# A change to a kernel

A Trainium2 kernel in Tile for eight cores. Each change is traced through the code before it is run; then its result is given, and at the end why.

## The inputs

From the reference program:

~~~python
kernel_name = 'mk_adj_resnorm_d1_adj_r2_11efc2'
_drawn_inputs = setup_float32
def setup_float32(seed: int=0):
    np.random.seed(seed)
    _w = jnp.asarray
    def _rec_inputs():
        import jax
        import jax.numpy as jnp
        _gk = jax.random.key(0)
        x = -0.0005207 + 1.001 * jax.random.normal(jax.random.fold_in(_gk, 1), (4096, 256), jnp.float32)
        _w = (1.0 + jnp.arange(4096, dtype=jnp.float32)) ** (-0.5)
        _w = _w / _w.mean()
        _pij = jnp.clip(0.00195312 * _w[:, None] * _w[None, :], 0.0, 1.0)
        _a = jax.random.uniform(jax.random.fold_in(_gk, 2), (4096, 4096)) < _pij
        _af = _a.astype(jnp.float32)
        adj = _af
        return (x, adj)
    x, adj = _rec_inputs()
    def _L0_gnn_setup():
        import jax, jax.numpy as jnp
        import numpy as np
        N = 2048
        INPUT_DIM = 256
        KEY_DIM = 64
        OUT_DIM = 256
        N_HEADS = 8
        def _xavier_normal(key, shape, gain):
            fan_in, fan_out = (shape[-2], shape[-1])
            std = gain * (2.0 / (fan_in + fan_out)) ** 0.5
            return jax.random.normal(key, shape, dtype=jnp.float32) * std
        key = jax.random.key(0)
        kx, ka, kk, kq, kv, ko = jax.random.split(key, 6)
        gain = 2.0 ** 0.5
        node_matrix = jax.random.normal(kx, (N, INPUT_DIM), dtype=jnp.float32)
        adjacency_matrix = jax.random.randint(ka, (N, N), 0, 2).astype(jnp.float32)
        Wks = _xavier_normal(kk, (N_HEADS, INPUT_DIM, KEY_DIM), gain)
        Wqs = _xavier_normal(kq, (N_HEADS, INPUT_DIM, KEY_DIM), gain)
        Wvs = _xavier_normal(kv, (N_HEADS, INPUT_DIM, KEY_DIM), gain)
        Wo = _xavier_normal(ko, (N_HEADS, KEY_DIM, OUT_DIM), gain)
        return {'node_matrix': node_matrix, 'adjacency_matrix': adjacency_matrix, 'Wks': Wks, 'Wqs': Wqs, 'Wvs': Wvs, 'Wo': Wo}
    _L0_gnn_all = _L0_gnn_setup()
    _L0_gnn_in = {k: v for k, v in _L0_gnn_all.items() if k in ('Wks', 'Wqs', 'Wvs', 'Wo')}
    del _L0_gnn_all
    return {'x': x, 'adj': adj, 'L0_gnn_Wks': _L0_gnn_in['Wks'], 'L0_gnn_Wqs': _L0_gnn_in['Wqs'], 'L0_gnn_Wvs': _L0_gnn_in['Wvs'], 'L0_gnn_Wo': _L0_gnn_in['Wo']}
def setup_float32(seed=0):
    import zlib
    import numpy as np
    out = dict(_drawn_inputs(seed))
    spreads = {}
    factors = {}
    for name, (base, spread) in spreads.items():
        noise = np.random.default_rng([zlib.crc32(name.encode()), seed]).standard_normal(out[name].shape)
        drawn = base * np.exp(spread * noise) if base else spread * noise
        out[name] = jnp.asarray(drawn.astype(out[name].dtype))
    for name, factor in factors.items():
        out[name] = (out[name] * factor).astype(out[name].dtype)
    return out
def setup_inputs():
    return {k: jnp.asarray(v).astype(jnp.bfloat16) for k, v in setup_float32(0).items()}
~~~

## The kernel

This version passes the check below.

~~~python
import ml_dtypes
import numpy as np
import concourse.bass as bass
from concourse import mybir
dt = mybir.dt
ALU = mybir.AluOpType
ACTF = mybir.ActivationFunctionType
AX = mybir.AxisListType
BF, F32, I32, U32 = dt.bfloat16, dt.float32, dt.int32, dt.uint32
BIG = 1.0e16
BLOCKS = ((0, 512, 48), (512, 1024, 40), (1536, 1024, 32), (2560, 1024, 24), (3584, 512, 16))
NCAND = sum(b[2] for b in BLOCKS)
TAKE = (11, 9, 6, 6, 0)
NEAR = (30, 24, 20, 18, 12)
NNEAR = sum(NEAR) - 32
PARTS = ((1, 0, 128), (2, 0, 128), (3, 0, 128), (0, 32, 128), (0, 0, 32))
NREST = NCAND - 32
def input_shard_spec():
    return {}
def groups_of_rows():
    deg = np.minimum(256.0 / np.sqrt(1.0 + 8.0 * np.arange(512)), 256.0) + 1.0
    tot, cnt = np.zeros(32), np.zeros((32, 4), int)
    g, k = np.zeros(512, int), np.zeros(512, int)
    for n in range(512):
        free = [l for l in range(32) if cnt[l, n % 4] < 4]
        l = min(free, key=lambda i: (tot[i] + (16 - cnt[i].sum()) * 5.0, i))
        g[n], k[n] = l, cnt[l].sum()
        cnt[l, n % 4] += 1
        tot[l] += deg[n]
    return g, k
def constants():
    bf = ml_dtypes.bfloat16
    g, k = groups_of_rows()
    n = np.arange(512)
    ind = np.zeros((128, 4, 32), np.float32)
    ind[n % 128, n // 128, g] = 2.0 ** (k + 8)
    p = np.arange(128)
    sel = np.zeros((128, 4, 2, 8, 16), np.float32)
    for t in range(4):
        for lq in range(8):
            for kk in range(16):
                sel[p % 32 == 8 * t + lq, t, kk // 8, lq, kk] = 1
    msk = np.zeros((128, 4, 32), np.float32)
    msk[p, p // 32, :] = 1
    rep = np.zeros((128, 8, 8, 16), np.float32)
    for h in range(8):
        rep[p, p // 16, h, p % 16] = -BIG
    ident = np.eye(128, dtype=np.float32)
    bits = np.zeros((128, NCAND + 33), np.int32)
    o = 0
    om = NCAND + 1
    for (start, _, cap), take in zip(BLOCKS, TAKE):
        bits[:, o : o + cap] = 0x40000000 | start // 512
        bits[:, om : om + take] = start + 8 * (p // 32)[:, None]
        o, om = o + cap, om + take
    bits[:, :NCAND] |= (p // 32 << 3)[:, None]
    bits[:, NCAND] = 1 << (p % 8)
    q = 16 * g + k
    rows = np.zeros((128, 10, 4), np.int32)
    for core in range(8):
        rows[q % 128, core, q // 128] = 8 * n + core
    for i, (t, lo, hi) in enumerate(PARTS):
        here = (q // 128 == t) & (q % 128 >= lo) & (q % 128 < hi)
        rows[q[here] % 128 - lo, 8 + i // 4, i % 4] = n[here]
    iota = np.arange(256).reshape(1, 256).astype(bf)
    places = np.broadcast_to(2.0 ** (np.arange(16, dtype=np.float32) + 8), (128, 16))
    first = np.concatenate([ind.reshape(128, -1).astype(bf), ident.astype(bf), rows.reshape(128, -1).view(bf)], 1)
    rest = np.concatenate([a.reshape(128, -1) for a in (sel, msk, rep, places)], 1).astype(bf)
    return first, rest, bits, iota
def kernel(tc, ins, outs):
    nc = tc.nc
    x, adj = ins["x"], ins["adj"]
    wk, wq, wv, wo = (ins["L0_gnn_" + n] for n in ("Wks", "Wqs", "Wvs", "Wo"))
    out = outs[0]
    c_first, c_rest, c_bits, c_iota = constants()
    d_first = nc.inline_tensor(c_first, name="c_first")
    d_rest = nc.inline_tensor(c_rest, name="c_rest")
    d_bits = nc.inline_tensor(c_bits, name="c_bits")
    d_iota = nc.inline_tensor(c_iota, name="c_iota")
    adj_n = adj[:, :].rearrange("(u p r) m -> r p u m", u=4, r=8)
    out_n = out[:, :].rearrange("(n r) d -> n (r d)", r=8)
    with tc.sbuf_pool(name="per", bufs=1) as per:
        first = per.tile([128, c_first.shape[1]], BF, name="first")
        rest = per.tile([128, c_rest.shape[1]], BF, name="rest")
        bits = per.tile([128, NCAND + 33], I32, name="bits")
        iota = per.tile([1, 256], BF, name="iota")
        nodes_q = per.tile([128, 4], I32, name="nodes_q")
        ones = per.tile([128, 32], BF, name="ones")
        eps = per.tile([128, 1], F32, name="eps")
        A = [per.tile([128, 4, cols], BF, name=f"A{b}") for b, (_, cols, _) in enumerate(BLOCKS)]
        xq = per.tile([128, 4, 256], BF, name="xq")
        GT = per.tile([128, 2, 32, 128], BF, name="GT")
        YT = per.tile([128, 2, 8, 512], BF, name="YT")
        wq_s = per.tile([128, 2, 8, 64], BF, name="wq_s")
        wk_s = per.tile([128, 2, 8, 64], BF, name="wk_s")
        wv_s = per.tile([128, 2, 8, 64], BF, name="wv_s")
        wo_s = per.tile([128, 4, 256], BF, name="wo_s")
        nc.vector.memset(ones[:], 1.0)
        nc.vector.memset(eps[:], 1e-5)
        nc.scalar.dma_start(out=first[:], in_=d_first[:, :])
        nc.scalar.dma_start(out=iota[:], in_=d_iota[:, :])
        pid = nc.partition_id()
        nc.scalar.preload_act_table_set("natural_log_exp_and_others")
        def block(b):
            start, cols, _ = BLOCKS[b]
            return nc.sync.dma_start(out=A[b][:], in_=adj_n[bass.ds(pid, 1), :, :, start : start + cols])
        for b in range(4):
            last = block(b)
        with tc.issue_after(last.ins):
            last = nc.sync.dma_start(out=bits[:], in_=d_bits[:, :])
        def later_loads():
            nc.gpsimd.memset(A[4][0:1, 0, 0:1], 0.0)
            start, cols, _ = BLOCKS[4]
            loads = [(A[4][:], adj_n[bass.ds(pid, 1), :, :, start : start + cols])]
            def weights(w, ws):
                for c in range(2):
                    loads.append((ws[:, c, :, :], w[:, c * 128 : (c + 1) * 128, :].rearrange("h d k -> d h k")))
            weights(wk, wk_s)
            weights(wq, wq_s)
            loads.append((rest[:], d_rest[:, :]))
            weights(wv, wv_s)
            loads.append((wo_s[:], wo[:, :, :].rearrange("(a b) k o -> (b k) a o", b=2)))
            before = last
            for to, of in loads:
                with tc.issue_after(before.ins):
                    before = nc.sync.dma_start(out=to, in_=of)
        ind = first[:, 0:128].rearrange("p (u l) -> p u l", u=4)
        ident = first[:, 128:256]
        rows_i = first[:, 256:336].bitcast(I32).rearrange("p (r t) -> p r t", t=4)
        sel = rest[:, 0:1024].rearrange("p (t h f) -> p t h f", t=4, h=2)
        msk = rest[:, 1024:1152].rearrange("p (s r) -> p s r", s=4)
        rep = rest[:, 1152:2176].rearrange("p (l f) -> p l f", l=8)
        bit = bits[:, NCAND : NCAND + 1]
        rows = first[:, 320:336].bitcast(U32)
        every = [per.tile([hi - lo, 8, 256], BF, name=f"every{i}") for i, (_, lo, hi) in enumerate(PARTS)]
        flags = per.tile([128, 8, 16], BF, name="flags")
        class Tail:
            def __init__(self, i, sb, pp, tag="e", bufs=1):
                t, lo, hi = PARTS[i]
                self.tag, self.bufs = tag, bufs
                self.i, self.t, self.lo, self.n, self.sb, self.pp = i, t, lo, hi - lo, sb, pp
            def heads(self):
                q = 128 * self.t + self.lo
                self.pz = self.pp.tile([128, 4, 128], F32, name="pz", tag=self.tag, bufs=self.bufs)
                for a in range(4):
                    for b in range(2):
                        for c in range(2):
                            nc.tensor.matmul(self.pz[64 * b : 64 * b + 64, a, 0 : self.n], lhsT=wv_s[:, c, 2 * a + b, :], rhs=YT[:, c, 2 * a + b, q : q + self.n], start=c == 0, stop=c == 1)
            def heads_out(self, copy=nc.scalar.copy):
                self.ZT = self.sb.tile([128, 4, 128], BF, name="ZT", bufs=2)
                copy(self.ZT[:, :, 0 : self.n], self.pz[:, :, 0 : self.n])
            def residual(self):
                self.po = self.pp.tile([128, 256], F32, name="po", tag=self.tag, bufs=self.bufs)[0 : self.n, :]
                nc.tensor.matmul(self.po, lhsT=ident[:, self.lo : self.lo + self.n], rhs=xq[:, self.t, :], start=True, stop=False)
            def outputs(self):
                for a in range(4):
                    nc.tensor.matmul(self.po, lhsT=self.ZT[:, a, 0 : self.n], rhs=wo_s[:, a, :], start=False, stop=a == 3)
            def moments(self):
                st = self.sb.tile([128, 6], F32, name="bst", bufs=2)[0 : self.n, :]
                self.mv = self.sb.tile([128, 2], F32, name="mv", bufs=2)[0 : self.n, :]
                nc.vector.bn_stats(out=st, in_=self.po)
                nc.vector.bn_aggr(out=self.mv, in_=st)
            def root(self):
                self.rs = rs = self.sb.tile([128, 2], F32, name="rs", bufs=2)[0 : self.n, :]
                nc.scalar.activation(rs[:, 0:1], self.mv[:, 1:2], ACTF.Ln, bias=eps[0 : self.n, :])
                nc.scalar.activation(rs[:, 1:2], rs[:, 0:1], ACTF.Exp, scale=-0.5)
            def center(self):
                self.ctr = self.sb.tile([128, 256], F32, name="ctr")[0 : self.n, :]
                nc.vector.tensor_scalar(self.ctr, self.po, self.mv[:, 0:1], None, ALU.subtract)
            def scaled(self):
                self.mine = self.sb.tile([128, 256], BF, name="mine", bufs=5)[0 : self.n, :]
                nc.vector.tensor_scalar(self.mine, self.ctr, self.rs[:, 1:2], None, ALU.mult)
            def norm(self):
                self.mine = self.sb.tile([128, 256], BF, name="mine", bufs=5)[0 : self.n, :]
                nc.vector.tensor_scalar(self.mine, self.po, self.mv[:, 0:1], self.rs[:, 1:2], ALU.subtract, ALU.mult)
        def send(t, cc):
            cc.remote_dma_broadcast_einops(every[t.i][:], t.mine, remote_sem=cc.sems[t.i], repeat="R p f -> S p R f")
            cc.wait_inc(cc.sems[t.i], 16, acquire=[every[t.i][:]])
        stores = []
        def store(t):
            one = nc.gpsimd.indirect_dma_start(
                out=out_n, out_offset=bass.IndirectOffsetOnAxis(ap=rows[0 : t.n, t.i : t.i + 1], axis=0), in_=every[t.i][:].rearrange("p r d -> p (r d)"), in_offset=None
            )
            for other in stores:
                tc.declare_no_dep(one.ins, other, reason="the parts hold different rows")
            stores.append(one.ins)
        group = [list(range(8))]
        with tc.sbuf_pool(name="fast", bufs=1) as fs, tc.psum_pool(name="fastp", bufs=2) as pp:
            with tc.collective(replica_groups=group, shared_outs=[flags[:]] + [e[:] for e in every], sems=6) as cc:
                full = attention(tc, x, pid, A, nodes_q, rows_i, xq, GT, YT, wq_s, wk_s, ind, ident, iota, ones, sel, msk, rep, bit, bits, flags, fs, pp, cc, Tail, send, store, later_loads)
        with tc.If(full > 0):
            dense(tc, x, A, GT, YT, ind, rest[:, 2176:2192], ident)
            with tc.sbuf_pool(name="again", bufs=1) as sb, tc.psum_pool(name="againp", bufs=2) as pp:
                parts = [Tail(i, sb, pp) for i in range(len(PARTS))]
                with tc.collective(replica_groups=group, shared_outs=[e[:] for e in every], sems=len(PARTS)) as cc:
                    for t in parts:
                        for stage in (t.heads, t.heads_out, t.residual, t.outputs, t.moments, t.root, t.norm):
                            stage()
                        send(t, cc)
                stores.clear()
                for t in parts:
                    store(t)
def attention(tc, x, pid, A, nodes_q, rows_i, xq, GT, YT, wq_s, wk_s, ind, ident, iota, ones, sel, msk, rep, bit, bits, flags, fs, pp, cc, Tail, send, store, later_loads):
    nc = tc.nc
    ovf = fs.tile([128, 8], F32, name="ovf")
    idxM = fs.tile([128, 3, 32], U32, name="idxM")
    idxS = fs.tile([128, 16], U32, name="idxS")
    B4 = fs.tile([128, 4, 192], BF, name="B4")
    Bh = [fs.tile([128, 128 * m], BF, name=f"Bh{l}") for l, m in enumerate((4, 2))]
    nc.vector.memset(Bh[0][:, 448:512], 1.0)
    nc.vector.memset(Bh[1][:, 128:192], 1.0)
    cand = fs.tile([128, NCAND], F32, name="cand")
    ki = fs.tile([128, NCAND], I32, name="ki")
    km = fs.tile([128, 32], I32, name="km")
    kr = fs.tile([128, NREST], I32, name="kr")
    Ps = [fs.tile([128, 512], BF, name=f"Pp{i}") for i in range(4)]
    for t in Ps:
        nc.vector.memset(t[:, 192:320], 0.0)
    def self_loops(b):
        start, cols, _ = BLOCKS[b]
        for u in range(4):
            lo, hi = max(start, 1024 * u), min(start + cols, 1024 * u + 1024)
            if lo < hi:
                v = A[b][:, u, lo - start : hi - start].rearrange("p (n r) -> p n r", r=8)[:, :, bass.ds(pid, 1)]
                d = slice((lo - 1024 * u) // 8, (hi - 1024 * u) // 8)
                one = nc.vector.tensor_tensor(out=v, in0=v, in1=ident[:, d].unsqueeze(2), op=ALU.max)
        return one
    for b in range(4):
        looped = self_loops(b)
        if b == 1:
            nc.vector.tensor_copy(out=nodes_q[:].unsqueeze(1), in_=rows_i[:, bass.ds(pid, 1), :])
            for t in range(4):
                gathered = nc.gpsimd.indirect_dma_start(out=xq[:, t, :], out_offset=None, in_=x[:, :], in_offset=bass.IndirectOffsetOnAxis(ap=nodes_q[:, t : t + 1].bitcast(U32), axis=0))
            with tc.issue_after(gathered.ins):
                later_loads()
    srcs, keys, offs = [], [], []
    kim = fs.tile([128, 32], I32, name="kim")
    o = om = near = far = 0
    def key(b):
        start, cols, cap = BLOCKS[b]
        n = cols // 4
        pw = pp.tile([128, 256], F32, name="pw", tag="a")
        av = A[b][:].rearrange("p u (a s e) -> p u s e a", s=4, e=8)
        io = iota[:].rearrange("p (e a) -> p e a", e=8)[:, :, 0 : n // 8]
        for s in range(4):
            nc.tensor.matmul(pw[32 * s : 32 * s + 32, 0:n], lhsT=ones[0:1, :], rhs=io, start=True, stop=False, tile_position=(0, 32 * s))
        for u in range(4):
            for s in range(4):
                keyed = nc.tensor.matmul(pw[32 * s : 32 * s + 32, 0:n], lhsT=ind[:, u, :], rhs=av[:, u, s, :, :], start=False, stop=u == 3, tile_position=(0, 32 * s))
        srcs.append(pw[:, 0:n])
        keys.append(fs.tile([128, n], F32, name=f"key{b}"))
        return keyed
    for b in range(4):
        keyed = key(b)
    for b, (_, _, cap) in enumerate(BLOCKS):
        offs.append((o, om, near, far))
        o, om, near, far = o + cap, om + TAKE[b], near + NEAR[b] - TAKE[b], far + cap - NEAR[b]
    def rounds(b, lo, hi):
        o = offs[b][0]
        for r in range(lo, hi):
            m8 = cand[:, o + 8 * r - 8 : o + 8 * r]
            if r:
                nc.vector.match_replace(out=keys[b][:], in_to_replace=m8, in_values=srcs[b], imm_value=-1.0)
                srcs[b] = keys[b][:]
            nc.vector.max(out=cand[:, o + 8 * r : o + 8 * r + 8], in_=srcs[b])
    def take(b, dst, at, lo, hi, copy):
        o = offs[b][0]
        copy(ki[:, o + lo : o + hi], cand[:, o + lo : o + hi])
        nc.vector.scalar_tensor_tensor(dst[:, at : at + hi - lo], ki[:, o + lo : o + hi], 5, bits[:, o + lo : o + hi], ALU.logical_shift_left, ALU.bitwise_or)
    def close(b, copy):
        rounds(b, -(-TAKE[b] // 8), -(-NEAR[b] // 8))
        take(b, kr, offs[b][2], TAKE[b], NEAR[b], copy)
    for b in range(4):
        rounds(b, 0, -(-TAKE[b] // 8))
        o, om = offs[b][0:2]
        (nc.scalar.copy if b < 3 else nc.vector.tensor_copy)(kim[:, om : om + TAKE[b]], cand[:, o : o + TAKE[b]])
        if b < 2:
            close(b, nc.scalar.copy)
    m1 = fs.tile([128, 32], I32, name="m1")
    m2 = fs.tile([128, 32], I32, name="m2")
    nc.vector.tensor_scalar(m1[:], kim[:], 5, 7, ALU.logical_shift_right, ALU.bitwise_and)
    nc.vector.tensor_scalar(m2[:], kim[:], 31, 5, ALU.bitwise_and, ALU.logical_shift_left)
    nc.vector.tensor_tensor(out=m1[:], in0=m1[:], in1=bits[:, NCAND + 1 :], op=ALU.add)
    nc.vector.tensor_tensor(out=m1[:], in0=m1[:], in1=m2[:], op=ALU.add)
    listed = nc.vector.transpose(out=idxM[:, 0, :], in_=m1[:].bitcast(U32))
    with tc.issue_after(looped.ins):
        close(2, nc.vector.tensor_copy)
    with tc.issue_after(listed.ins):
        self_loops(4)
        close(3, nc.vector.tensor_copy)
    with tc.issue_after(keyed.ins):
        key4 = key(4)
    close(4, nc.vector.tensor_copy)
    for b in range(4):
        o, om = offs[b][0:2]
        nc.vector.scalar_tensor_tensor(km[:, om : om + TAKE[b]], kim[:, om : om + TAKE[b]], 5, bits[:, o : o + TAKE[b]], ALU.logical_shift_left, ALU.bitwise_or)
    kn = fs.tile([128, NNEAR], F32, name="kn")
    sq = fs.tile([128, 32], F32, name="sq")
    sp = fs.tile([32, 64], I32, name="sp")
    krf, spf = kr[:].bitcast(F32), sp[:].bitcast(F32)
    src = krf[:, 0:NNEAR]
    for r in range(4):
        nc.vector.max(out=sq[:, 8 * r : 8 * r + 8], in_=src)
        if r < 3:
            nc.vector.match_replace(out=kn[:], in_to_replace=sq[:, 8 * r : 8 * r + 8], in_values=src, imm_value=0.0)
            src = kn[:]
    c3 = fs.tile([32, 4, 24], F32, name="c3")
    for s in range(4):
        nc.vector.tensor_copy(c3[:, s, :], sq[32 * s : 32 * s + 32, 8:32])
    c3v = c3[:].rearrange("p s r -> p (s r)")
    nc.vector.memset(c3v[0:1, :], 0.0)
    for q in range(4):
        nc.vector.max(out=spf[:, 32 + 8 * q : 40 + 8 * q], in_=c3v)
        nc.vector.tensor_copy(spf[:, 8 * q : 8 * q + 8], sq[32 * q : 32 * q + 32, 0:8])
        nc.vector.match_replace(out=c3v, in_to_replace=spf[:, 32 + 8 * q : 40 + 8 * q], in_values=c3v, imm_value=0.0)
    st = fs.tile([32, 2, 32], U32, name="st")
    nodes(nc, fs, sp[:], 32, 64, "s", st[:])
    stv = st[:].rearrange("p a (x y) -> p a x y", y=2)
    for par in range(2):
        for hi in range(2):
            d = 64 * par + 32 * hi
            spilled = nc.vector.tensor_copy(out=idxS[d : d + 32, :], in_=stv[:, hi, :, par])
    def gather(idx, name, bufs):
        t = fs.tile([128, 256], BF, name=name, bufs=bufs)
        nc.gpsimd.indirect_dma_start(out=t[:], out_offset=None, in_=x[:, :], in_offset=bass.IndirectOffsetOnAxis(ap=idx, axis=0))
        return t
    pairs = [4, 5, 6, 7, 8, 9, 10, 11, 12, 13, 14, 15, 1, 2, 3]
    members = {pr: [2 * pr, 2 * pr + 1] for pr in pairs}
    xm, xs = {}, {}
    def main_rows(prs):
        for pr in prs:
            for l in members[pr]:
                xm[l] = gather(idxM[:, 0, l : l + 1], "xm", 30)
    def spill_rows(prs):
        for pr in prs:
            xs[pr] = gather(idxS[:, pr : pr + 1], "xs", 15)
    class Pair:
        def __init__(self, pr):
            self.pr, self.gs = pr, members[pr]
        def gather(self):
            main_rows([self.pr])
            spill_rows([self.pr])
        def rows(self):
            self.pt = pp.tile([128, 2, 3, 128], BF, name="ptx", tag="a")
            for c in range(2):
                for l in self.gs:
                    nc.tensor.transpose(self.pt[:, c, 2 * (l % 2), :], xm[l][:, c * 128 : c * 128 + 128], ident)
                nc.tensor.transpose(self.pt[:, c, 1, :], xs[self.pr][:, c * 128 : c * 128 + 128], ident)
        def rows_out(self, copy=nc.scalar.copy):
            self.XT = fs.tile([128, 2, 3, 128], BF, name="XT", bufs=4)
            copy(self.XT[:], self.pt[:])
        def scores(self):
            XTv = self.XT[:].rearrange("p c b r -> p c (b r)").rearrange("p c (g r) -> p c g r", g=2)
            self.ps = ps = pp.tile([128, 2, 192], F32, name="ps", tag="b")
            for l in self.gs:
                i = l % 2
                nc.tensor.matmul(ps[:, i, :], lhsT=GT[:, 0, l, :], rhs=XTv[:, 0, i, :], start=True, stop=False)
                m, q = (64, 0) if i else (0, 128)
                nc.tensor.matmul(ps[:, i, m : m + 128], lhsT=rep[:, l % 8, :], rhs=B4[:, l // 8, 0:128], start=False, stop=False, skip_group_check=True)
                nc.tensor.matmul(ps[:, i, q : q + 64], lhsT=rep[:, l % 8, :], rhs=B4[:, l // 8, 128:192], start=False, stop=False, skip_group_check=True)
                nc.tensor.matmul(ps[:, i, :], lhsT=GT[:, 1, l, :], rhs=XTv[:, 1, i, :], start=False, stop=True)
        def top(self):
            self.nm = fs.tile([128, 2], F32, name="nm", bufs=4)
            nc.vector.tensor_reduce(out=self.nm[:], in_=self.ps[:], axis=AX.X, op=ALU.max, negate=True)
        def exps(self):
            self.Pw = Ps[self.pr % 4]
            self.P = [self.Pw[:, 0:192], self.Pw[:, 320:512]]
            self.sm = fs.tile([128, 2], F32, name="sm", bufs=4)
            for l in self.gs:
                i = l % 2
                nc.scalar.activation(self.P[i], self.ps[:, i, :], ACTF.Exp, bias=self.nm[:, i : i + 1], accum_out=self.sm[:, i : i + 1])
        def recip(self):
            nc.vector.reciprocal(self.sm[:], self.sm[:])
        def scale(self, copy=nc.vector.tensor_copy):
            P, sm = self.P, self.sm
            for l in self.gs:
                i = l % 2
                if copy == nc.scalar.copy:
                    nc.scalar.mul(P[i], P[i], sm[:, i : i + 1])
                else:
                    nc.vector.tensor_scalar(P[i], P[i], sm[:, i : i + 1], None, ALU.mult)
        def turn(self):
            self.pt = pp.tile([128, 4, 128], BF, name="ptp", tag="c", bufs=1)
            for i in range(4):
                nc.tensor.transpose(self.pt[:, i, :], self.Pw[:, 128 * i : 128 * i + 128], ident)
        def turn_out(self, copy=nc.vector.tensor_copy):
            self.PT = fs.tile([128, 4, 128], BF, name="PT", bufs=3)
            copy(self.PT[:], self.pt[:])
        def sums(self):
            self.py = pp.tile([128, 2, 2, 128], F32, name="py", tag="d", bufs=2)
            for l in self.gs:
                i = l % 2
                for c in range(2):
                    nc.tensor.matmul(self.py[:, i, c, :], lhsT=xm[l][:, c * 128 : c * 128 + 128], rhs=self.PT[:, 3 * i, :], start=True, stop=False)
                    nc.tensor.matmul(self.py[:, i, c, :], lhsT=xs[self.pr][:, c * 128 : c * 128 + 128], rhs=self.PT[:, 1 + i, :], start=False, stop=True)
        def sums_out(self, copy):
            dst = YT[:, :, :, 32 * self.pr + 16 * 0:32 * self.pr + 32].rearrange("p c h (g k) -> p (c h) g k", k=16)
            src = self.py[:].rearrange("p g c (h k) -> p (c h) g k", k=16)
            copy(dst, src)
    class Heavy:
        def __init__(self, l):
            self.l, self.n, self.B, self.XT = l, (4, 2)[l], Bh[l], [None, None]
            self.half = [None, None]
        def gather(self):
            if not self.l:
                spill_rows([0])
            self.xg = [gather(idxM[:, i, self.l : self.l + 1], f"xg{self.l}{i}", 1) for i in range(self.n - 1)] + [xs[0]]
        def rows(self):
            self.pt = pp.tile([128, 2, 4, 128], BF, name="ptx0", tag="a")
            for c in range(2):
                for i in range(self.n):
                    nc.tensor.transpose(self.pt[:, c, i, :], self.xg[i][:, c * 128 : c * 128 + 128], ident)
        def half_rows(self, copy, c):
            self.half[c] = pp.tile([128, 4, 128], BF, name=f"ptx0{c}", tag="a")
            for i in range(self.n):
                nc.tensor.transpose(self.half[c][:, i, :], self.xg[i][:, c * 128 : c * 128 + 128], ident)
        def rows_out(self, copy, c):
            xt = fs.tile([128, 4, 128], BF, name=f"XT{self.l}{c}", bufs=1)
            copy(xt[:, 0 : self.n, :], self.half[c][:, 0 : self.n, :])
            self.XT[c] = xt
        def all_rows_out(self, copy):
            xt = fs.tile([128, 2, 4, 128], BF, name=f"XT{self.l}", bufs=1)
            copy(xt[:, :, 0 : self.n, :], self.pt[:, :, 0 : self.n, :])
            self.XT = [xt[:, 0], xt[:, 1]]
        def scores(self):
            w = 128 * self.n
            self.pw = pp.tile([128, 512], F32, name="ps0", tag="b")
            self.ps = self.pw[:, 0:w]
            for c in range(2):
                nc.tensor.matmul(self.ps, lhsT=GT[:, c, self.l, :], rhs=self.XT[c][:, 0 : self.n, :], start=c == 0, stop=False)
            nc.tensor.matmul(self.ps, lhsT=rep[:, self.l, :], rhs=self.B[:], start=False, stop=True)
        def top(self):
            self.nm = fs.tile([128, 1], F32, name="nm0", bufs=2)
            nc.vector.tensor_reduce(out=self.nm[:], in_=self.ps, axis=AX.X, op=ALU.max, negate=True)
        def exps(self):
            self.sm = fs.tile([128, 1], F32, name="sm0", bufs=2)
            self.Pw = fs.tile([128, 512], BF, name="P0", bufs=2)
            self.P = self.Pw[:, 0 : 128 * self.n]
            nc.scalar.activation(self.P, self.ps, ACTF.Exp, bias=self.nm[:], accum_out=self.sm[:])
        def recip(self):
            nc.vector.reciprocal(self.sm[:], self.sm[:])
        def scale(self, copy):
            if copy == nc.scalar.copy:
                nc.scalar.mul(self.P, self.P, self.sm[:])
            else:
                nc.vector.tensor_scalar(self.P, self.P, self.sm[:], None, ALU.mult)
        def turn(self):
            self.pt = pp.tile([128, 4, 128], BF, name="ptp0", tag="a")
            for i in range(self.n):
                nc.tensor.transpose(self.pt[:, i, :], self.P[:, 128 * i : 128 * i + 128], ident)
        def turn_out(self, copy):
            self.PT = fs.tile([128, 4, 128], BF, name="PT0", bufs=2)
            copy(self.PT[:, 0 : self.n, :], self.pt[:, 0 : self.n, :])
        def sums(self):
            self.py = pp.tile([128, 2, 128], F32, name="py0", tag="d", bufs=2)
            for c in range(2):
                for i in range(self.n):
                    nc.tensor.matmul(self.py[:, c, :], lhsT=self.xg[i][:, c * 128 : c * 128 + 128], rhs=self.PT[:, i, :], start=i == 0, stop=i == self.n - 1)
        def sums_out(self, copy):
            copy(YT[:, :, :, 16 * self.l : 16 * self.l + 16].rearrange("p c h k -> p (c h) k"), self.py[:].rearrange("p c (h k) -> p (c h) k", k=16))
    with tc.issue_after(spilled.ins):
        pb = pp.tile([128, 4, 128], F32, name="pb", tag="c", bufs=1)
        spread(nc, fs, km[:], 128, 32, sel, msk, pb, "m")
        unset(nc, fs, pb[:], bit, B4[:, :, 0:128], [128, 4, 128], "m")
        pb = pp.tile([128, 4, 64], F32, name="pb2", tag="c", bufs=1)
        spread(nc, fs, sp[:], 32, 64, sel, None, pb, "s")
        masked = unset(nc, fs, pb[:], bit, B4[:, :, 128:192], [128, 4, 64], "s")
    wkT = fs.tile([128, 4, 2, 128], BF, name="wkT")
    xqT = fs.tile([128, 2, 512], BF, name="xqT")
    QT = fs.tile([128, 4, 512], BF, name="QT")
    turn = [0]
    def bank(shape, dtype):
        turn[0] += 1
        return pp.tile(shape, dtype, name="pre", tag="bdbde"[turn[0] % 5], bufs=(2, 2, 2, 2, 1)[turn[0] % 5])
    def queries(t):
        pq = bank([128, 4, 128], F32)
        for a in range(4):
            for c in range(2):
                nc.tensor.matmul(pq[:, a, :], lhsT=wq_s[:, c, 2 * a : 2 * a + 2, :].rearrange("p a b -> p (a b)"), rhs=xqT[:, c, 128 * t : 128 * t + 128], start=c == 0, stop=c == 1)
        nc.scalar.mul(QT[:, :, 128 * t : 128 * t + 128], pq[:], 0.125)
    def g_part(t, i, pg):
        c, odd = i // 2, i % 2
        d = 64 * odd
        for j in range(4):
            last = nc.tensor.matmul(pg[:, j, :], lhsT=wkT[d : d + 64, j, c, :], rhs=QT[d : d + 64, j, 128 * t : 128 * t + 128], start=True, stop=True)
        nc.scalar.copy(GT[:, c, 8 * t : 8 * t + 8, :].rearrange("p l (j o k) -> p o j l k", o=2, k=16)[:, odd, :, :, :], pg[:].rearrange("p h (l k) -> p h l k", k=16))
        return last
    def gs(t):
        for i in range(4):
            last = g_part(t, i, bank([128, 4, 128], F32))
        return last
    def g(i):
        g_part((3, 0)[i // 4], i % 4, pp.tile([128, 4, 128], F32, name="pg", tag="e", bufs=1))
    with tc.issue_after(keyed.ins):
        for c in range(2):
            pt = bank([128, 4, 128], BF)
            for a in range(4):
                nc.tensor.transpose(pt[:, a, :], wk_s[:, c, 2 * a : 2 * a + 2, :].rearrange("p a b -> p (a b)"), ident)
            nc.scalar.copy(wkT[:, :, c, :], pt[:])
        for c in range(2):
            pt = bank([128, 4, 128], BF)
            for t in range(4):
                nc.tensor.transpose(pt[:, t, :], xq[:, t, 128 * c : 128 * c + 128], ident)
            nc.scalar.copy(xqT[:, c, :], pt[:].rearrange("p t q -> p (t q)"))
    with tc.issue_after(key4.ins):
        queries(1)
        queries(2)
        gs(1)
        queries(0)
        queries(3)
        gs(2)
        ready = gs(3)
    srt = fs.tile([128, 72], I32, name="srt")
    srtf = srt[:].bitcast(F32)
    flag = fs.tile([128, 16], BF, name="flag")
    kw = fs.tile([128, NREST], F32, name="kw")
    lim = float(np.array([0x40000000 | 1 << 13], np.int32).view(np.float32)[0])
    def lists():
        for r in range(3, 6):
            for b in range(3):
                if -(-NEAR[b] // 8) <= r < BLOCKS[b][2] // 8:
                    rounds(b, r, r + 1)
                    yield
        for b in range(5):
            take(b, kr, NNEAR + offs[b][3], NEAR[b], BLOCKS[b][2], nc.scalar.copy)
        yield
        nc.vector.match_replace(out=kw[:], in_to_replace=sq[:, 0:8], in_values=krf, imm_value=0.0)
        yield
        for r in range(9):
            m8 = srtf[:, 8 * r : 8 * r + 8]
            nc.vector.max(out=m8, in_=kw[:])
            yield
            if r < 8:
                nc.vector.match_replace(out=kw[:], in_to_replace=m8, in_values=kw[:], imm_value=0.0)
                yield
        nodes(nc, fs, srt[:, 0:64], 128, 64, "x", idxM[:, 1:3, :])
        yield
    def masks():
        for l, o in enumerate((384, 192)):
            nc.scalar.copy(Bh[l][:, 0:128], B4[:, 0, 0:128])
            nc.scalar.copy(Bh[l][:, o : o + 64], B4[:, 0, 128:192])
        ws = []
        for i in range(2):
            w = fs.tile([128, 2, 128], BF, name=f"wx{i}")
            wb = fs.tile([128, 2, 32], I32, name=f"wbx{i}")
            ws.append(w)
            for j in range(2):
                nc.vector.tensor_scalar(wb[:, j, :], srt[:, 32 * i : 32 * i + 32], 13 + 8 * j, 255, ALU.logical_shift_right, ALU.bitwise_and)
            yield
            for j in range(2):
                nc.vector.tensor_tensor(out=w[:, j, :].rearrange("p (s r) -> p s r", s=4), in0=wb[:, j, :].unsqueeze(1).to_broadcast([128, 4, 32]), in1=msk, op=ALU.mult)
            yield
        pb = pp.tile([128, 2, 128], F32, name="pb3", tag="c", bufs=1)
        for i in range(2):
            for j in range(2):
                nc.tensor.matmul(pb[:, i, :], lhsT=sel[:, 0, j, :], rhs=ws[i][:, j, :], start=j == 0, stop=j == 1)
        yield
        ua = fs.tile([128, 2, 128], I32, name="uax")
        nc.scalar.copy(ua[:], pb[:])
        yield
        nc.vector.tensor_scalar(ua[:], ua[:], bit, None, ALU.bitwise_and)
        yield
        nc.vector.tensor_scalar(Bh[0][:, 128:384].rearrange("p (a b) -> p a b", a=2), ua[:], 0.0, None, ALU.is_equal)
        yield
    left = fs.tile([128, 4], F32, name="left")
    def overflow():
        nc.vector.memset(ovf[:], 0.0)
        for b in range(4):
            o = offs[b][0] + BLOCKS[b][2]
            nc.vector.tensor_scalar(ovf[:, b : b + 1], cand[:, o - 1 : o], 256.0, None, ALU.is_ge)
            yield
        nc.vector.match_replace(out=keys[4][:], in_to_replace=cand[:, NCAND - 8 :], in_values=keys[4][:], imm_value=-1.0)
        yield
        nc.vector.tensor_reduce(out=left[:, 1:2], in_=krf[:, NNEAR:], axis=AX.X, op=ALU.max)
        nc.vector.tensor_reduce(out=left[:, 0:1], in_=keys[4][:], axis=AX.X, op=ALU.max)
        yield
        nc.vector.match_replace(out=kn[:], in_to_replace=sq[:, 24:32], in_values=kn[:], imm_value=0.0)
        nc.vector.tensor_reduce(out=left[0:32, 3:4], in_=c3v, axis=AX.X, op=ALU.max)
        yield
        nc.vector.tensor_scalar(ovf[:, 4:5], left[:, 0:1], 256.0, None, ALU.is_ge)
        nc.vector.tensor_reduce(out=left[:, 2:3], in_=kn[:], axis=AX.X, op=ALU.max)
        yield
        nc.vector.tensor_scalar(ovf[0:32, 7:8], left[0:32, 3:4], lim, None, ALU.is_ge)
        nc.vector.tensor_tensor(out=left[:, 1:2], in0=left[:, 1:2], in1=left[:, 2:3], op=ALU.max)
        yield
        nc.vector.tensor_scalar(ovf[:, 5:6], srtf[:, 64:65], lim, None, ALU.is_ge)
        nc.vector.tensor_scalar(ovf[:, 6:7], left[:, 1:2], lim, None, ALU.is_ge)
        yield
        nc.vector.memset(flag[:], 0.0)
        for s in range(4):
            nc.vector.memset(ovf[32 * s : 32 * s + 1, 6:7], 0.0)
        yield
        nc.vector.tensor_reduce(out=flag[:, 0:1], in_=ovf[:], axis=AX.X, op=ALU.max)
        yield
    def background():
        yield from lists()
        yield from masks()
        yield from overflow()
    E = mybir.EngineType
    with tc.manual_schedule(engines={E.PE, E.Activation, E.DVE, E.Pool}):
        items = [Pair(pr) for pr in pairs] + [Heavy(0), Heavy(1)]
        parts = [Tail(i, fs, pp) for i in range(3)] + [Tail(3, fs, pp, "b", 2), Tail(4, fs, pp, "a", 2)]
        tails = dict(zip((3, 7, 11, 14, 16), parts))
        n = len(items)
        behind = background()
        def work(count):
            for _ in range(count):
                next(behind, None)
        main_rows(pairs[0:5])
        spill_rows(pairs[0:5])
        ahead = 5
        with tc.issue_after(masked.ins):
            work(3)
        for k in range(-1, 7):
            it = lambda j: items[j] if 0 <= j < n else None
            early = k < 12
            if (j := k + ahead) >= 5 and (a := it(j)):
                a.gather()
            if early and (a := it(k + 1)):
                if k < 0:
                    with tc.issue_after(ready.ins):
                        a.rows()
                else:
                    a.rows()
            if a := it(k):
                a.scores()
            if not early and (a := it(k + 1)):
                a.rows()
            if (t := tails.get(k - 5)):
                t.heads()
            if (t := tails.get(k - 6)):
                t.residual()
                t.outputs()
            if a := it(k - 4):
                a.sums_out(nc.scalar.copy if a.pr % 3 == 0 else nc.vector.tensor_copy)
            if a := it(k):
                a.top()
            if a := it(k - 1):
                a.recip()
            work(1)
            if a := it(k - 1):
                a.scale()
            if a := it(k + 1):
                a.rows_out()
            if a := it(k - 2):
                a.turn()
            if a := it(k - 3):
                a.sums()
            work(1 + (k >= 8))
            if a := it(k):
                a.exps()
            if (t := tails.get(k - 5)):
                t.heads_out()
            if a := it(k - 2):
                a.turn_out()
            if (t := tails.get(k - 7)):
                t.norm()
            if (t := tails.get(k - 6)):
                t.moments()
                t.root()
            work(1 + (k >= 8))
            if 2 <= k < 6:
                g(k + 2)
        for a in items[12:]:
            a.gather()
        stages = dict(T="rows", X="rows_out", S="scores", M="top", E="exps", R="recip", C="scale", U="turn", Q="turn_out", Y="sums", Z="sums_out")
        tail_stages = dict(h="heads", x="residual", o="outputs", z="heads_out", b="moments", r="root", c="center", n="norm")
        order = """
            S7 T8 U5 m1 Z3' Y4 R6 M7 Q5' h1 m2 E7 X8 m3 Y5 Z4 m4 z1' T9 m5 R7 m6 x1 X9' S8 m7 C6 C7' o1 M8 U6 Z5' b1 S9 Q6 E8 T10 g1 m8 M9 U7 Y6 m9 X10 E9 m10 R8
            m11 S10 Q7' C8 R9 Z6' M10 U8 Y7 r1 w1 E10 Q8 T11 C9 Y8 q1 Z7 X11' U9 n1 s1 t1 Q9' S11 w2 R10 h2 w3 C10' Z8 T12 M11 Y9 X12' w4 z2 E11 S12 U10 R11 x2 w5
            C11' M12 T13 E12 o2 X13 w6 Q10' b2 S13 R12 Z9' g2 w7 f C12 U11 M13 Y10 Q11' E13 Z10 T14 U12 X14 Y11 R13 Q12 S14 C13' Z11 r2 M14 U13 q2 Y12 Q13 E14 n2
            s2 t2 Ta15 R14 Tb15 C14' Xa15 h3 Xb15 Z12 T16 S15 X16' z3 U14 M15 Y13 Q14' S16 E15 Z13 Y14 M16 x3 o3 Z14' R15 C15 E16 h4 b3 v1 R16 x4 g3 U15 C16 z4'
            U16 r3 Q15 o4 q3 Q16' n3 Y15 b4 Y16 v2 Z15 x5 Z16' g4 r4 h5 q4 n4 v3 z5' o5 b5 g5 c5 r5 q5 n5 s3 s4 t3 s5 t4 t5
        """
        for word in order.split():
            copy = nc.scalar.copy if word[-1] == "'" else nc.vector.tensor_copy
            a, j = word[0], word[1:].strip("'")
            if word == "f":
                work(100)
                cc.remote_dma_broadcast_einops(flags[:], flag[:], remote_sem=cc.sems[5], repeat="R p f -> S p R f")
                cc.wait_inc(cc.sems[5], 16, acquire=[flags[:]])
            elif word == "v1":
                fr = fs.tile([128, 1], BF, name="fr")
                nc.vector.tensor_reduce(out=fr[:], in_=flags[:, :, 0], axis=AX.X, op=ALU.max)
            elif word == "v2":
                pov = pp.tile([1, 1], F32, name="pov", tag="c", bufs=1)
                nc.tensor.matmul(pov[:], lhsT=fr[:], rhs=ones[:, 0:1], start=True, stop=True)
            elif word == "v3":
                ovi = fs.tile([1, 1], I32, name="ovi")
                nc.vector.tensor_copy(out=ovi[:], in_=pov[:])
            elif a in "mw":
                work(1)
            elif a == "s":
                send(parts[int(j) - 1], cc)
            elif a == "t":
                store(parts[int(j) - 1])
            elif a == "z":
                parts[int(j) - 1].heads_out(copy)
            elif word == "n5":
                parts[4].scaled()
            elif a in tail_stages:
                getattr(parts[int(j) - 1], tail_stages[a])()
            elif j[0] in "ab":
                (items[15].rows_out if a == "X" else items[15].half_rows)(copy, "ab".index(j[0]))
            elif word.startswith("X16"):
                items[16].all_rows_out(copy)
            elif a in "XQZC":
                getattr(items[int(j)], stages[a])(copy)
            elif a in stages:
                getattr(items[int(j)], stages[a])()
    return nc.values_load(ovi[0:1, 0:1], min_val=0, max_val=128)
def nodes(nc, pool, keys, p, n, tag, dst):
    t1 = pool.tile([p, n], I32, name="t1" + tag)
    t2 = pool.tile([p, n], I32, name="t2" + tag)
    t3 = pool.tile([p, n], I32, name="t3" + tag)
    nc.vector.tensor_scalar(t1[:], keys, 7, 9, ALU.bitwise_and, ALU.logical_shift_left)
    nc.vector.tensor_scalar(t2[:], keys, 10, 7, ALU.logical_shift_right, ALU.bitwise_and)
    nc.vector.scalar_tensor_tensor(t3[:], keys, 0x3F8, t2[:], ALU.bitwise_and, ALU.bitwise_or)
    nc.vector.tensor_tensor(out=t1[:], in0=t1[:], in1=t3[:], op=ALU.add)
    nc.vector.transpose(out=dst.rearrange("p a l -> p (a l)"), in_=t1[:].bitcast(U32))
def spread(nc, pool, keys, p, n, sel, msk, dst, tag, ts=(0, 1, 2, 3)):
    wb = pool.tile([p, 2, n], I32, name="wb" + tag, bufs=2)
    nc.vector.tensor_scalar(wb[:, 0, :], keys, 13, 255, ALU.logical_shift_right, ALU.bitwise_and)
    nc.vector.tensor_scalar(wb[:, 1, :], keys, 21, 255, ALU.logical_shift_right, ALU.bitwise_and)
    if msk is None:
        w = pool.tile([p, 2, n], BF, name="w" + tag)
        nc.vector.tensor_copy(out=w[:], in_=wb[:])
    else:
        w = pool.tile([p, 2, 4 * n], BF, name="w" + tag, bufs=2)
        for i in range(2):
            nc.vector.tensor_tensor(
                out=w[:, i, :].rearrange("p (s r) -> p s r", s=4),
                in0=wb[:, i, :].unsqueeze(1).to_broadcast([p, 4, n]),
                in1=msk,
                op=ALU.mult,
            )
    for j, t in enumerate(ts):
        for i in range(2):
            nc.tensor.matmul(dst[:, j, :], lhsT=sel[0:p, t, i, :], rhs=w[:, i, :], start=i == 0, stop=i == 1)
def unset(nc, pool, src, bit, dst, shape, tag):
    a = pool.tile(shape, I32, name="ua" + tag)
    nc.scalar.copy(a[:], src)
    nc.vector.tensor_scalar(a[:], a[:], bit, None, ALU.bitwise_and)
    return nc.vector.tensor_scalar(dst, a[:], 0.0, None, ALU.is_equal)
def dense(tc, x, A, GT, YT, ind, places, ident):
    nc = tc.nc
    with tc.sbuf_pool(name="dn", bufs=1) as dn, tc.psum_pool(name="dnp", bufs=2) as pp:
        X = dn.tile([128, 32, 256], BF, name="X")
        XT = dn.tile([128, 2, 4096], BF, name="dXT")
        nc.sync.dma_start(out=X[:], in_=x[:, :].rearrange("(c p) d -> p c d", p=128))
        perm = dn.tile([128, 4, 512], BF, name="perm")
        nc.vector.tensor_tensor(
            out=perm[:].rearrange("p u (l k) -> p (u l) k", k=16),
            in0=ind.rearrange("p u l -> p (u l)").unsqueeze(2).to_broadcast([128, 128, 16]),
            in1=places.unsqueeze(1).to_broadcast([128, 128, 16]),
            op=ALU.is_equal,
        )
        for a in A:
            nc.vector.tensor_scalar(a[:], a[:], -1.0, None, ALU.add)
        for half in range(2):
            for b in range(8):
                pt = pp.tile([128, 4, 128], BF, name="dpt")
                for i in range(4):
                    nc.tensor.transpose(pt[:, i, :], X[:, 4 * b + i, half * 128 : half * 128 + 128], ident)
                nc.vector.tensor_copy(out=XT[:, half, 512 * b : 512 * b + 512], in_=pt[:].rearrange("p a b -> p (a b)"))
        S = dn.tile([128, 4096], F32, name="dS")
        P = dn.tile([128, 4096], BF, name="dP")
        PT = dn.tile([128, 32, 128], BF, name="dPT")
        R = dn.tile([128, 4, 8, 16], BF, name="dR")
        mx8 = dn.tile([128, 8], F32, name="mx8")
        nm = dn.tile([128, 1], F32, name="dnm")
        sm = dn.tile([128, 1], F32, name="dsm")
        with tc.For_i(0, 32, 1) as l:
            sl = perm[:].rearrange("p u (l k) -> p u l k", k=16)[:, :, bass.ds(l, 1), :]
            for u in range(4):
                nc.vector.tensor_scalar(R[:, u, :, :], sl[:, u, :, :].to_broadcast([128, 8, 16]), BIG, None, ALU.mult)
            for b in range(8):
                a, o = next((A[i], 512 * b - s) for i, (s, w, _) in enumerate(BLOCKS) if s <= 512 * b < s + w)
                ps = pp.tile([128, 512], F32, name="dps")
                for c in range(2):
                    nc.tensor.matmul(ps[:], lhsT=GT[:, c, bass.ds(l, 1), :].rearrange("p a f -> p (a f)"), rhs=XT[:, c, 512 * b : 512 * b + 512], start=c == 0, stop=False)
                for u in range(4):
                    nc.tensor.matmul(ps[:], lhsT=R[:, u, :, :].rearrange("p h k -> p (h k)"), rhs=a[:, u, o : o + 512], start=False, stop=u == 3)
                nc.scalar.copy(S[:, 512 * b : 512 * b + 512], ps[:])
                nc.vector.reduce_max(out=mx8[:, b : b + 1], in_=ps[:], axis=AX.X)
            nc.vector.tensor_reduce(out=nm[:], in_=mx8[:], axis=AX.X, op=ALU.max, negate=True)
            nc.scalar.activation(P[:], S[:], ACTF.Exp, bias=nm[:], accum_out=sm[:])
            nc.vector.reciprocal(sm[:], sm[:])
            nc.vector.tensor_scalar(P[:], P[:], sm[:], None, ALU.mult)
            for b in range(8):
                pt = pp.tile([128, 4, 128], BF, name="dpt")
                for i in range(4):
                    nc.tensor.transpose(pt[:, i, :], P[:, (4 * b + i) * 128 : (4 * b + i + 1) * 128], ident)
                nc.vector.tensor_copy(out=PT[:, 4 * b : 4 * b + 4, :], in_=pt[:])
            py = pp.tile([128, 2, 128], F32, name="dpy")
            for c in range(2):
                for b in range(32):
                    nc.tensor.matmul(py[:, c, :], lhsT=X[:, b, c * 128 : c * 128 + 128], rhs=PT[:, b, :], start=b == 0, stop=b == 31)
            for c in range(2):
                nc.vector.tensor_copy(
                    out=YT[:, c, :, :].rearrange("p h (l k) -> p h l k", k=16)[:, :, bass.ds(l, 1), :],
                    in_=py[:, c, :].rearrange("p (h l k) -> p h l k", l=1, k=16),
                )
~~~

## The check

Each version is built for the chip and then run in the instruction-level simulator with its race detector on. The run must end, and the outputs must be finite and agree with the reference within bounds. A version can fail by a data race, a semaphore race, a deadlock, NaN or inf, wrong values, a read of memory that it has not written, or a refusal by the build. The simulator fills memory that was never written with NaN and refuses most reads of bytes that still belong to an earlier tile. Tile gives a tile its slot at its first write; tiles of one tag take their slots in the order in which the code first writes them, while other ready work may be reordered; a deadlock over slots is found when the kernel is built.

## Change 1, to the kernel above

~~~diff
--- before.py
+++ after.py
@@ -609,8 +609,6 @@
         main_rows(pairs[0:5])
         spill_rows(pairs[0:5])
         ahead = 5
-        with tc.issue_after(masked.ins):
-            work(3)
         for k in range(-1, 7):
             it = lambda j: items[j] if 0 <= j < n else None
             early = k < 12
@@ -637,7 +635,7 @@
                 a.top()
             if a := it(k - 1):
                 a.recip()
-            work(1)
+            work(k > 0)
             if a := it(k - 1):
                 a.scale()
             if a := it(k + 1):
@@ -646,7 +644,7 @@
                 a.turn()
             if a := it(k - 3):
                 a.sums()
-            work(1 + (k >= 8))
+            work(k >= 0)
             if a := it(k):
                 a.exps()
             if (t := tails.get(k - 5)):
@@ -658,15 +656,15 @@
             if (t := tails.get(k - 6)):
                 t.moments()
                 t.root()
-            work(1 + (k >= 8))
+            work(k >= 0)
             if 2 <= k < 6:
                 g(k + 2)
-        for a in items[12:]:
+        for a in items[12:15]:
             a.gather()
         stages = dict(T="rows", X="rows_out", S="scores", M="top", E="exps", R="recip", C="scale", U="turn", Q="turn_out", Y="sums", Z="sums_out")
         tail_stages = dict(h="heads", x="residual", o="outputs", z="heads_out", b="moments", r="root", c="center", n="norm")
         order = """
-            S7 T8 U5 m1 Z3' Y4 R6 M7 Q5' h1 m2 E7 X8 m3 Y5 Z4 m4 z1' T9 m5 R7 m6 x1 X9' S8 m7 C6 C7' o1 M8 U6 Z5' b1 S9 Q6 E8 T10 g1 m8 M9 U7 Y6 m9 X10 E9 m10 R8
+            l1 l2 S7 l3 l4 T8 l5 l6 l7 U5 m1 Z3' Y4 R6 M7 Q5' h1 m2 E7 X8 m3 Y5 Z4 m4 z1' T9 m5 R7 m6 x1 X9' S8 m7 C6 C7' o1 M8 U6 Z5' b1 S9 Q6 E8 T10 g1 m8 M9 U7 Y6 m9 X10 E9 m10 R8
             m11 S10 Q7' C8 R9 Z6' M10 U8 Y7 r1 w1 E10 Q8 T11 C9 Y8 q1 Z7 X11' U9 n1 s1 t1 Q9' S11 w2 R10 h2 w3 C10' Z8 T12 M11 Y9 X12' w4 z2 E11 S12 U10 R11 x2 w5
             C11' M12 T13 E12 o2 X13 w6 Q10' b2 S13 R12 Z9' g2 w7 f C12 U11 M13 Y10 Q11' E13 Z10 T14 U12 X14 Y11 R13 Q12 S14 C13' Z11 r2 M14 U13 q2 Y12 Q13 E14 n2
             s2 t2 Ta15 R14 Tb15 C14' Xa15 h3 Xb15 Z12 T16 S15 X16' z3 U14 M15 Y13 Q14' S16 E15 Z13 Y14 M16 x3 o3 Z14' R15 C15 E16 h4 b3 v1 R16 x4 g3 U15 C16 z4'
@@ -688,8 +686,11 @@
             elif word == "v3":
                 ovi = fs.tile([1, 1], I32, name="ovi")
                 nc.vector.tensor_copy(out=ovi[:], in_=pov[:])
-            elif a in "mw":
+            elif a in "lmw":
                 work(1)
+                if word == "l5":
+                    for heavy in items[15:]:
+                        heavy.gather()
             elif a == "s":
                 send(parts[int(j) - 1], cc)
             elif a == "t":
~~~

### Trace

1. The hunks in order.
 - Hunk 1 drops `with tc.issue_after(masked.ins): work(3)` before the loop. It touches the `background()` generator and the added edges on the vector engine.
 - Hunk 2 turns the first `work(1)` of the loop body into `work(k > 0)`.
 - Hunk 3 turns `work(1 + (k >= 8))` after `sums` into `work(k >= 0)`.
 - Hunk 4 does the same after the tail stages, and narrows `items[12:]` to `items[12:15]`, so the gathers of the two `Heavy` items (tags `xs`, `xg..`, reading `idxS` and `idxM`) leave that place. The order string gains `l1` to `l7` around `S7`, `T8` and before `U5`.
 - Hunk 5 lets `a in "lmw"` run `work(1)`, and at `l5` gathers `items[15:]`.

2. First come the yields of the generator, since every move is a shift along it. In `lists`, `-(-NEAR[b] // 8)` gives 4, 3, 3 for b = 0, 1, 2 and the caps over 8 give 6, 5, 4. At r = 3, b1 and b2 run; at r = 4, b0 and b1; at r = 5, b0. That is 5 yields. The five `take` calls share yield 6, and the `kw` match_replace is 7. The nine rounds give 9 + 8 = 17, reaching 24. `nodes(... idxM[:, 1:3, :])` runs in the call that ends at yield 25. `masks` starts in call 26: two yields for each i reach 29, the `pb3` matmuls run in call 30, and calls 31 to 33 finish `Bh[0]`. `overflow` has 4 + 8 = 12, ending at 45.

3. Old count: 3 before the loop, then `k` from -1 to 6, eight trips of 3, so 27 calls before the gathers of `items[12:]`. `nodes` (25) was therefore traced before `Heavy.gather`.
 New count: k = -1 gives 0 + 0 + 0. k = 0 gives 0 + 1 + 1 = 2. k = 1 to 6 give 3 each, 18. The total is 20. `range(True)` and `range(False)` are legal in Python, because a bool is an int.
 `l1` to `l4` reach 24, `l5` is call 25, and `l6` and `l7` reach 27. From `m1` on, the generator stands where it stood before.

4. Is `idxM[:, 1:3, :]` written before `Heavy` reads it? `Heavy(0).gather` reads `idxM[:, i, 0:1]` for i = 0, 1, 2, and `Heavy(1)` reads i = 0. In the changed branch, `work(1)` comes first and `if word == "l5"` after it. Call 25 runs from after yield 24 through `nodes(nc, fs, srt[:, 0:64], 128, 64, "x", idxM[:, 1:3, :])`. The transpose that fills planes 1 and 2 is thus traced before the gathers, with no call to spare. Had one earlier call been lost, the index would be unwritten memory. The sum 20 + 5 = 25 is exact, and Tile then puts the wait between the vector transpose and the gather.

5. Does the new branch catch `l5` before any other? `word` is neither `f` nor `v1` to `v3`. The branch `a in "lmw"` stands ahead of `tail_stages` and `stages`, and no other word begins with `l`. `items` holds 15 pairs, so `items[15:]` is exactly `Heavy(0)` and `Heavy(1)`. `items[12:15]` plus this gathers each of the last five items once.

6. Slots of the gathered rows. `xm` takes 30 tiles in 30 buffers. `xs` has 15 buffers and 16 tiles: fifteen pairs and then `xs[0]`. The sixteenth must wait for the first, `xs[4]`, of items[0]. Its last reader is `sums` of items[0], which the loop issues at k = 3 through `it(k - 3)`. That precedes `l5`, as it preceded the old place, and the gathers of items 12 to 14 still come before the sixteenth. `Heavy(0)` calls `spill_rows([0])` before it uses `xs[0]`, and `Heavy(1)` follows it in the list. The `xg` tags have one use each, so no slot cycle forms.

7. First reads of the rows. `Ta15`, `Tb15` and `T16` come far later in the string, after `f`. `T12`, `T13` and `T14` read pairs gathered just before the string. `Pair.rows` at `T8` reads items[8], gathered at k = 3. No read moved ahead of its gather.

8. Could Pool and the vector engine now wait on each other? Pool's order is items 5 to 11 in the loop, items 12 to 14, the two heavies, and then the sends and stores. The heavies wait for the vector transpose of call 25. That work needs `kw`, `srt` and `sq`, which depend on no heavy row. Conversely, the transpose may have to follow earlier gathers that read `idxM` plane 0, if ordering were kept for the whole tile. Those gathers need only fresh `xm` and `xs` buffers and indices written long before. Every wait points back in trace order.

9. Does removing the edges on `masked` leave anything unordered? The edges were an order on the vector queue, not a data wait; reads and writes of `cand`, `keys` and `kr` are tracked on their own. The first background call now comes at k = 0 after `a.top()` of items[0]. That `top` reads `ps`, whose matmuls read `B4[:, l // 8, 128:192]`, which the `masked` instruction writes. So the work comes behind `masked` anyway, in the written vector order. The variable `masked` stays assigned and unused, which is harmless.

10. Vector and ScalarE crossing at call 6: the five `take` calls copy `cand` to `ki` on ScalarE, then shift on the vector engine. Call 6 now falls at the first `work` of k = 2 (calls 1 and 2 at k = 0; 3 to 5 at k = 1). ScalarE has before it `rows_out` of items[2] and `exps` of items[1]. The latter waits for `top` of items[1], traced at k = 1. `scale` of items[1] follows on the vector engine, after the shifts. All waits again go backwards.

11. In-place chains: `match_replace` on `kw` with `m8` from the preceding `max` runs nearly back to back at `l1` to `l4`. The Trainium skill's VectorE page warns that the DRAIN does not make a same-engine read after write safe; here Tile supplies the semaphores, since these instructions are in no critical section. The order of the calls is that of one generator, so the values are unchanged.

12. PSUM: does any tag's first-write order change? Calls 1 to 29 allocate no PSUM. `pb3` (tag `c`, one buffer) is in call 30, at `m3`, just as before, since both versions stand at 27 before `m1`. The neighbours `U5`, `Q5'` and `U6` on tag `c` keep their places. `S7` and `T8` keep their order on tags `b` and `a`.

13. Call 26 moves to `l6`: ScalarE copies `B4` into `Bh` after `S7` and `T8` instead of before. `Bh` is first read by `S15`, much later, and call 33 fills its middle at `m6`, well before `S15`. The `f` word runs `work(100)`, so the flag is complete before its broadcast, and `lists` and `overflow` lose no step.

14. The change defers background steps and the heavy gathers without altering data. The riskiest access is the heavies' read of `idxM[:, 1:3, :]` at `l5`, closed by call 25 running `nodes` in the `work(1)` directly above it. The `xs` slot reuse closes at `sums` of items[0]. The forecast is that the version passes, with some residue for how manual order treats queue neighbours.

Verdict before the run: it passes the check (chance of passing: 94 in 100).

### Result

The version passed the check.

## Why change 1 passed

A near version read memory that it had not written, or went out of bounds:

~~~text
concourse.bass_interp.WorkerFailure: Worker process crashed during simulation: 1 (exit code 1), 2 (exit code 1), 3 (exit code 1), 4 (exit code 1), 5 (exit code 1), 6 (exit code 1), 7 (exit code 1), 8 (exit code 1)
Worker 1 raised RuntimeError: Attempt to read data for sbuf tensor idxM_149 (id: 32) accessed memory that's uninitialized
(The other workers' errors are in this exception's `raised`, and on stderr.)
~~~

From that version to this one:

~~~diff
--- before.py
+++ after.py
@@ -660,10 +660,10 @@
             if 2 <= k < 6:
                 g(k + 2)
-        for a in items[12:]:
+        for a in items[12:15]:
             a.gather()
         stages = dict(T="rows", X="rows_out", S="scores", M="top", E="exps", R="recip", C="scale", U="turn", Q="turn_out", Y="sums", Z="sums_out")
         tail_stages = dict(h="heads", x="residual", o="outputs", z="heads_out", b="moments", r="root", c="center", n="norm")
         order = """
-            l1 l2 S7 l3 l4 T8 l5 l6 l7 l8 l9 l10 U5 m1 Z3' Y4 R6 M7 Q5' h1 m2 E7 X8 m3 Y5 Z4 m4 z1' T9 m5 R7 m6 x1 X9' S8 m7 C6 C7' o1 M8 U6 Z5' b1 S9 Q6 E8 T10 g1 m8 M9 U7 Y6 m9 X10 E9 m10 R8
+            l1 l2 S7 l3 l4 T8 l5 l6 l7 U5 m1 Z3' Y4 R6 M7 Q5' h1 m2 E7 X8 m3 Y5 Z4 m4 z1' T9 m5 R7 m6 x1 X9' S8 m7 C6 C7' o1 M8 U6 Z5' b1 S9 Q6 E8 T10 g1 m8 M9 U7 Y6 m9 X10 E9 m10 R8
             m11 S10 Q7' C8 R9 Z6' M10 U8 Y7 r1 w1 E10 Q8 T11 C9 Y8 q1 Z7 X11' U9 n1 s1 t1 Q9' S11 w2 R10 h2 w3 C10' Z8 T12 M11 Y9 X12' w4 z2 E11 S12 U10 R11 x2 w5
             C11' M12 T13 E12 o2 X13 w6 Q10' b2 S13 R12 Z9' g2 w7 f C12 U11 M13 Y10 Q11' E13 Z10 T14 U12 X14 Y11 R13 Q12 S14 C13' Z11 r2 M14 U13 q2 Y12 Q13 E14 n2
@@ -689,4 +689,7 @@
             elif a in "lmw":
                 work(1)
+                if word == "l5":
+                    for heavy in items[15:]:
+                        heavy.gather()
             elif a == "s":
                 send(parts[int(j) - 1], cc)
~~~

The place most easily broken is the gather of the heavy items. `Heavy(0)` reads `idxM[:, i, self.l : self.l + 1]` for i up to 2, and planes 1 and 2 are written only by `nodes(nc, fs, srt[:, 0:64], 128, 64, "x", idxM[:, 1:3, :])`, which the 25th `next` on `background()` traces. After the change the loop makes 0 + 2 + 6·3 = 20 calls, so `l5` is call 25. In its branch `work(1)` stands above `if word == "l5":`, so the transpose is traced before the gathers, and Tile can order the read behind it.

The near version kept `for a in items[12:]:` in front of the order string, so `Heavy(0)` was traced before any `l` word. Its message names `idxM_149` as uninitialized, and plane 0 had been written long before by the transpose `listed`, so the read was of plane 1 or 2. The diff leaves the `work` lines of the loop alone, so 20 calls came before that gather, five short of `nodes`; `l1` to `l10` came too late for it. Tile finds dependencies from the accesses traced so far, so it orders a read only behind writes already traced. The original kernel was protected by 3 + 8·3 = 27 calls before `items[12:]`.

The trace in hindsight. The forecast was right, and steps 3 and 4 decided it: 20 calls in the loop, call 25 at `l5`, the gathers after it.

Step 12 is loose in "`U5`, `Q5'` and `U6` on tag `c` keep their places": `turn_out` allocates its tile from `fs`, so `Q5'` takes no tag `c` slot and only reads the one that `U5` took; `U5` and `U6` take one each. The conclusion stands, since `pb3` still comes in call 30 at `m3`, between them.

Recounted and right: 25 calls to `nodes`, 27 before `m1`, `pb3` at `m3`, 45 yields in all, sixteen `xs` tiles in 15 buffers.

The result settles the slot doubt of step 6 and the queue doubts of steps 8 to 10 for the build and the simulator; a chip was not run.

To carry over. When work drawn from a generator is delayed, count the `next` calls up to the one that writes a buffer, and check that every reader of what that call writes is traced after it.
